# A change to a kernel

A Trainium2 kernel in raw Bass. Each change is traced through the code before it is run; then its result is given, and at the end why.

## The inputs

From the reference program:

~~~python
kernel_name = 'mk_prb_d1_jaxref_r4_4b138d'
~~~

The reference program's inputs, by name, type and shape:

~~~text
L0_attn_x: float32 [2, 4096, 512]
L0_attn_qk_w: float32 [512, 512]
L0_attn_vg_w: float32 [1024, 512]
L0_attn_o_w: float32 [512, 512]
L0_attn_a_w: float32 [16, 512]
L0_attn_b_w: float32 [16, 512]
L0_attn_b_bias: float32 [16]
L0_attn_beta_bias: float32 [16]
L0_attn_A_log: float32 [16]
L0_attn_dt_bias: float32 [16]
L0_attn_q_conv_w: float32 [256, 1, 4]
L0_attn_k_conv_w: float32 [256, 1, 4]
L0_attn_v_conv_w: float32 [512, 1, 4]
L0_ffn_gate_up_packed: int32 [2816, 64]
L0_ffn_gate_up_scales: float16 [4, 2816]
L0_ffn_down_packed: int32 [512, 176]
L0_ffn_down_scales: float16 [11, 512]
~~~

## The kernel

This version passes the check below. Parts that the changes do not touch are left out, as marked.

~~~python
from contextlib import ExitStack
import numpy as np
import concourse.bass as bass
from concourse import mybir
F32 = mybir.dt.float32
F16 = mybir.dt.float16
BF16 = mybir.dt.bfloat16
I32 = mybir.dt.int32
ALU = mybir.AluOpType
ACT = mybir.ActivationFunctionType
AX = mybir.AxisListType
P = 128
NB = 2
C = 512
KB = C // P
H, DK, DV = 16, 16, 32
# ... lines 17 to 22 stand in the diff
NQKV = 8
TAPS = 4
# ... lines 25 to 27 left out
class Counts:
    def __init__(self, nc, ctx, per, credit):
        self.nc, self.ctx, self.per, self.credit = nc, ctx, per, credit
        self.sems, self.now, self.looked_back = {}, {}, set()
        self.apart = (nc.sync, nc.gpsimd)
# ... lines 33 to 36 left out
    def totals(self):
        per = {}
        for (name, where, _), k in self.now.items():
# ... lines 40 to 42 left out
class Pair:
    def __init__(self, cnt, base, off, where):
        self.cnt, self.base, self.off, self.where = cnt, base, off, where
# ... lines 46 to 52 left out
    def done(self, ins, name, n=1):
        ins.then_inc(self.cnt.sem(name), n)
        self.cnt.now[self.key(name)] = self.cnt.now.get(self.key(name), 0) + n
    def need(self, eng, name, k, back=0, apart=False):
        cnt = self.cnt
        if self.where == "prologue":
            eng.wait_ge(cnt.sem(name), k)
            return
        if back:
            cnt.looked_back.add(name)
        per = cnt.per.get(name, 1000)
        rest = (self.off - back) * per + k + (per if name in cnt.credit else 0)
        if cnt.per:
            assert k <= per and (rest >= 1 or isinstance(self.base, int)), (name, k, per, rest)
        if isinstance(self.base, int):
            eng.wait_ge(cnt.sem(name), max(self.base * per + rest, 1))
            return
        eng.wait_ge(cnt.sem(name), self.base * per + max(rest, 1))
        if apart or eng in cnt.apart:
            eng.sem_inc(cnt.sem("carrier"), 1)
    def own(self, eng, name, apart=False):
        self.need(eng, name, self.cnt.now[self.key(name)], apart=apart)
def build(nc, A, out, per, credit):
    NIT = A["x"].shape[1] // P
    scr_a = nc.dram_tensor("scr_a", (NB, NC, CH, H, CH), F32).ap()
    scr_t = nc.dram_tensor("scr_t", (NB, NC, H, CH, CH), F32).ap()
    with ExitStack() as ctx:
        cnt = Counts(nc, ctx, per, credit)
        def sb(name, shape, dt=F32):
            return ctx.enter_context(nc.sbuf_tensor(name, shape, dt))
        wqkv = sb("wqkv", [P, KB, NQKV * P])
# ... lines 84 to 86 left out
        wgu = sb("wgu", [P, KB, 2 * FI])
        wdn = sb("wdn", [P, FM, C])
        cw = sb("cw", [P, NQKV, TAPS])
        ident = sb("ident", [P, P])
        later = sb("later", [P, P])
        upto = sb("upto", [P, P])
# ... lines 93 to 99 stand in the diff
        bias = sb("bias", [P, 2, 2 * H])
        biasS = sb("biasS", [P, 2 * H])
        alog = sb("alog", [P, H])
        negA = sb("negA", [P, H])
        eps = sb("eps", [P, 4])
# ... lines 105 to 107 left out
        inner = sb("inner", [P, FM, NB * P])
        cin = inner[:, :, :].rearrange("p m t -> p (m t)")[:, 0:NQKV * NB * (P + TAPS - 1)].rearrange(
            "p (m b t) -> p m b t", m=NQKV, b=NB)
        halo = sb("halo", [P, NQKV, NB, TAPS - 1])
        qkv = sb("qkv", [P, NQKV, NB * P])
        R = sb("R", [P, NB, H, DV + DK])
        sq = sb("sq", [P, NB, C])
# ... lines 115 to 118 left out
        kt = sb("kt", [P, NB, H * DK])
        knq = sb("knq", [P, NHALF, 2, 2, P])
        kbT = sb("kbT", [P, NHALF, P])
        qtT = sb("qtT", [P, NB, NHALF, P])
# ... lines 123 to 136 stand in the diff
        zz = sb("zz", [P, NB, 2 * H])
        ee = sb("ee", [P, NB, 2 * H])
# ... lines 139 to 141 left out
        ex = sb("ex", [P, NB, 2 * H + NHALF * NC])
# ... lines 143 to 149 left out
        so = sb("so", [P, NB, H])
        ro = sb("ro", [P, NB, H])
        ys = sb("ys", [P, NB])
        yr = sb("yr", [P, NB])
        st = sb("st", [P, NB, 6])
# ... lines 155 to 166 stand in the diff
        for kb in range(KB):
            for q in range(4):
                dq.append((A["gup"][PW * kb:PW * (kb + 1), q * QC:(q + 1) * QC],
                           A["gus"][kb:kb + 1, q * QC:(q + 1) * QC], wgu[:, kb, q * QC:(q + 1) * QC], QC))
        for m in range(FM):
            dq.append((A["dnp"][PW * m:PW * (m + 1), :], A["dns"][m:m + 1, :], wdn[:, m, :], C))
        N_LOAD = 16
        block = ctx.enter_context(nc.Block())
        pro = Pair(cnt, 0, 0, "prologue")
        def run(eng, step):
            step(eng, None, Pair(cnt, 0, 0, "first"), True)
            with eng.Fori(0, NIT - 2) as it:
                t = Pair(cnt, it, 0, "loop")
                step(eng, t, t.next(), True)
            t = Pair(cnt, NIT - 2, 0, "peeled")
# ... lines 182 to 193 stand in the diff
                    n.done(eng.dma_start(xt[:, b, :], A["x"][b, bass.ds((n.number + 1) * P, P), :]), "xl", 16)
            if t:
# ... lines 196 to 201 left out
            n.need(eng, "outd", 16 * NB, back=1)
            for b in range(NB):
                n.done(eng.dma_start(obuf[:, b, :], A["x"][b, bass.ds(n.number * P, P), :]), "xr", 16)
            for b in range(NB):
# ... lines 206 to 208 left out
                for c in range(NC):
                    p0 = (b * NC + c) * H
                    n.done(eng.dma_start(la[p0:p0 + H, :, :], scr_a[b, c].rearrange("j h i -> h j i")), "Al", 16)
            n.need(eng, "T", 1)
# ... lines 213 to 223 stand in the diff
                             (upto[:, :], A["upto"]), (tri[:, :], A["tri"]),
                             (bdmask[:, :], A["bdmask"]), (inch[:, :], A["inch"]),
                             (par[:, :], A["par"]), (shift[:, :], A["shift"]),
                             (cw[:, :, :], A["cw"]),
                             (alog[:, :], A["alog"].broadcast_to([P, H])),
                             (bias[:, 0, :], A["bias1"].broadcast_to([P, 2 * H])),
                             (bias[:, 1, :], A["bias2"].broadcast_to([P, 2 * H])),
# ... lines 231 to 234 left out
                pro.done(eng.dma_start(dst, src), "c0", 16)
            for b in range(NB):
                pro.done(eng.dma_start(xt[:, b, :], A["x"][b, 0:P, :]), "pxl", 16)
            for i, (words, scales, _, w) in enumerate(dq):
                if i >= 2:
                    pro.need(eng, "dq", i - 1)
                for j in range(W):
                    pro.done(eng.dma_start(raw[i % 2][j:P:W, 0:w], words), f"dl{i % 2}", 16)
                pro.done(eng.dma_start(scl[i % 2][:, 0:w], scales.broadcast_to([P, w])), f"dl{i % 2}", 16)
            run(eng, sp_step)
        def pool_step(eng, t, n, more):
            if not n:
                return
            def masked_g(b):
                n.done(eng.tensor_tensor(gm[:, :, :], g[:, b, :].unsqueeze(2).broadcast_to([P, H, CH]),
                                         tri[:, :].unsqueeze(1).broadcast_to([P, H, CH]), ALU.mult), "gm")
            n.need(eng, "g", 1)
            n.need(eng, "S", NB * NC, back=1)
            masked_g(0)
            n.need(eng, "ow", NB, back=1)
            for b in range(NB):
                n.done(eng.tensor_copy(kqn[:, b, 0:H * DK].rearrange("p (h d) -> p h d", d=DK),
                                       g[:, b, :].unsqueeze(2).broadcast_to([P, H, DK])), "gx")
            n.need(eng, "L", 1)
# ... lines 259 to 265 stand in the diff
        @block.gpsimd
        def _(eng):
            for name in sorted(credit):
                eng.sem_inc(cnt.sem(name), per[name])
            pro.need(eng, "c0", 16 * N_LOAD)
            run(eng, pool_step)
        def rsqrt(eng, tile, out_, in_, bias_, name, scale=1.0):
            tile.done(eng.activation(out_, in_, ACT.Ln, bias=bias_, scale=scale), name)
            tile.own(eng, name)
            tile.done(eng.activation(out_, out_, ACT.Exp, scale=-0.5), name)
        def act_step(eng, t, n, more):
            def project(m):
                if not n:
                    return
                n.need(eng, "pj", m + 1)
                if m == 0:
                    n.need(eng, "yd", NB, back=1)
                n.done(eng.activation(cin[:, m, :, TAPS - 1:], PS[:, 4 + m % 2, 0:NB * P].rearrange(
                    "p (b t) -> p b t", b=NB), ACT.Copy), "pcp")
                n.own(eng, "pcp")
                if m == 0:
                    n.need(eng, "halo", 1)
                    n.need(eng, "vT", NB, back=1)
                n.done(eng.activation(qkv[:, m, :].rearrange("p (b t) -> p b t", b=NB), cin[:, m, :, 0:P],
                                      ACT.Copy, scale=cw[:, m, 0:1]), "tap0")
            def ffn(m):
                n.need(eng, "gu", m + 1)
                if m >= 2:
                    n.need(eng, "h", m - 1)
                else:
                    n.need(eng, "h", FM, back=1)
# ... lines 297 to 304 stand in the diff
                                          ACT.Copy), "Ycp")
                    t.done(eng.activation(u[b].rearrange("p (k h s) -> p k h s", k=2, h=HG), XW[:, :, :, 0:DV],
                                          ACT.Copy), "Xcp")
            if n:
                for b in range(NB):
                    n.need(eng, "xT", b + 1)
                    n.need(eng, "gu", FM, back=1)
                    n.done(eng.activation(xnT[:, :, b * P:(b + 1) * P],
                                          PS[:, 4 + b, :].rearrange("p (k t) -> p k t", k=KB), ACT.Copy), "xTcp")
            if t:
                for b in range(NB):
                    t.need(eng, "YT", b + 1)
                    t.need(eng, "ku", NB * NC, back=1)
                    t.done(eng.activation(YT[:, b, :, :].rearrange("p f t -> p (f t)"), PS[:, 6 + b, 0:NHALF * P],
                                          ACT.Copy), "YTcp")
            project(0)
            if n:
                n.need(eng, "zab", 1)
                n.done(eng.activation(ee[:, :, :], zz[:, :, :], ACT.Exp), "e1")
                n.own(eng, "e1")
                n.done(eng.activation(lnz[:, :, :], ee[:, :, 0:H], ACT.Ln, bias=1.0), "ln1")
            for m in range(1, 5):
                project(m)
# ... lines 328 to 342 stand in the diff
                return
            n.need(eng, "cum", NB)
            n.need(eng, "S", NB * NC, back=1)
            n.done(eng.activation(ex[:, :, :].rearrange("p b n -> p (b n)"), PS[:, 2, 0:NB * (2 * H + NHALF * NC)],
                                  ACT.Exp), "gexp")
# ... lines 348 to 354 stand in the diff
            n.need(eng, "go", 1)
            n.need(eng, "o2", NB, back=1)
# ... lines 357 to 359 left out
            n.need(eng, "cv", NQKV)
            n.done(eng.activation(qkv[:, 4:NQKV, :], qkv[:, 4:NQKV, :], ACT.Silu), "sil")
            for b in range(NB):
                n.need(eng, "qkT", b + 1)
                n.need(eng, "oT", b + 1, back=1)
# ... lines 365 to 377 stand in the diff
                    n.need(eng, "gram", b)
                else:
                    n.need(eng, "gram", NB, back=1)
                for e in range(2):
                    n.done(eng.activation(knq[:, :, e, :, :], PS[:, 6, :].rearrange("p (w f t) -> p f w t", w=2,
                                                                                    f=NHALF),
                                          ACT.Copy, scale=par[:, e:e + 1]), "kqcp")
                n.need(eng, "kbT", b + 1)
                n.done(eng.activation(kbT[:, :, :].rearrange("p f t -> p (f t)"), PS[:, 7, 0:NHALF * P], ACT.Copy),
                       "kbcp")
# ... lines 388 to 403 stand in the diff
                n.own(eng, "ysq")
                rsqrt(eng, n, yr[:, b:b + 1], ys[:, b:b + 1], eps[:, 2:3], "yr", scale=1.0 / C)
        @block.scalar
        def _(eng):
            pro.need(eng, "c0", 16 * N_LOAD)
            pro.done(eng.activation(negA[:, :], alog[:, :], ACT.Exp), "pA")
            pro.need(eng, "pmv", 1)
            rsqrt(eng, pro, rst[:, :], mv[:, :, 1], eps[:, 1:2], "prst")
            run(eng, act_step)
        def bc(ap, n):
            return ap.unsqueeze(len(ap.shape)).broadcast_to(list(ap.shape) + [n])
        def ln_stats(eng, tile, name):
            for b in range(NB):
                tile.done(eng.bn_stats(st[:, b, :], xt[:, b, :]), name + "st")
            tile.own(eng, name + "st", apart=True)
# ... lines 419 to 424 left out
        def dequantise(eng):
            for i, (_, _, dst, w) in enumerate(dq):
                pro.need(eng, f"dl{i % 2}", 16 * (W + 1) * (i // 2 + 1))
                def step(ins):
                    pro.done(ins, "dv")
                    pro.own(eng, "dv")
                nb, a, s, q = nib[:, 0:w], t_a[:, 0:w], t_s[:, 0:w], t_g[:, 0:w]
                step(eng.tensor_tensor(nb, raw[i % 2][:, 0:w], shift[:, 0:1].broadcast_to([P, w]),
                                       ALU.logical_shift_right))
                step(eng.tensor_scalar(nb, nb, 15, None, ALU.bitwise_and))
                step(eng.tensor_scalar(s, nb, 8.0, 8.0, ALU.is_ge, ALU.mult))
                step(eng.tensor_tensor(a, nb, s, ALU.subtract))
                step(eng.tensor_scalar(q, a, 4.0, 0.0, ALU.subtract, ALU.max))
                pro.done(eng.tensor_scalar(s, s, -0.125, 0.5, ALU.mult, ALU.add), "dv")
                step(eng.tensor_tensor(q, q, a, ALU.add))
                step(eng.tensor_scalar(a, a, 6.0, 0.0, ALU.subtract, ALU.max))
                step(eng.scalar_tensor_tensor(out=q, in0=a, scalar=2.0, in1=q, op0=ALU.mult, op1=ALU.add))
# ... lines 442 to 449 stand in the diff
                    return
                for k in range(1, TAPS):
                    for mm in (m, m + 1):
                        if k == 1:
                            n.need(eng, "tap0", mm + 1)
                        elif mm == m:
                            n.own(eng, "cva")
                        acc = qkv[:, mm, :].rearrange("p (b t) -> p b t", b=NB)
                        ins = eng.scalar_tensor_tensor(out=acc, in0=cin[:, mm, :, k:k + P], scalar=cw[:, mm, k:k + 1],
                                                       in1=acc, op0=ALU.mult, op1=ALU.add)
                        n.done(ins, "cv" if k == TAPS - 1 else "cva")
            def ffn(m):
                n.need(eng, "sg", m + 1)
                if m == 0:
                    n.own(eng, "halo2")
                n.done(eng.tensor_tensor(inner[:, m, :], sg[:, m % 2, :], PS[:, 4 + m % 2, NB * P:2 * NB * P],
                                         ALU.mult), "h")
            def u_rows(c):
                s = slice(c * CH, (c + 1) * CH)
# ... lines 469 to 480 stand in the diff
                        k = 2 * H + f * NC + c
                        ins = eng.scalar_tensor_tensor(out=S[:, b, f, :], in0=S[:, b, f, :], scalar=ex[:, b, k:k + 1],
                                                       in1=tmp[:, f, :], op0=ALU.mult, op1=ALU.add)
                        t.done(ins, "S" if f == NHALF - 1 else "S0")
                    t.own(eng, "S")
            if n:
                n.need(eng, "yd", NB, back=1)
                n.done(eng.tensor_copy(cin[:, :, :, 0:TAPS - 1], halo[:, :, :, :]), "halo")
                n.need(eng, "ab", 1)
                n.done(eng.tensor_tensor(z[:, :, :], PS[:, 6, 0:NB * 2 * H].rearrange("p (b n) -> p b n", b=NB),
                                         biasS[:, :].unsqueeze(1).broadcast_to([P, NB, 2 * H]), ALU.add), "z0")
                n.own(eng, "z0")
                n.done(eng.tensor_scalar(zz[:, :, :], z[:, :, :], -1.0, None, ALU.mult), "za")
                n.own(eng, "za")
# ... lines 495 to 498 left out
            if n:
# ... lines 500 to 508 left out
                n.own(eng, "g0")
                n.done(eng.tensor_scalar(g[:, :, :], g[:, :, :], G_FLOOR, None, ALU.max), "g")
                n.own(eng, "b0")
                n.done(eng.tensor_scalar(bet[:, :, :], bet[:, :, :], 2.0, None, ALU.mult), "b0")
            for c in range(1, NC):
# ... lines 514 to 519 left out
            if t:
                for b in range(NB):
                    t.need(eng, "sqo", b + 1)
                    t.done(eng.tensor_reduce(so[:, b, :], sq[:, b, :].rearrange("p (h v) -> p h v", v=DV), AX.X,
# ... lines 524 to 540 stand in the diff
                    t.done(eng.tensor_tensor(obuf[:, b, :], obuf[:, b, :], PS[:, b, :], ALU.add), "of")
            if not n:
                return
            for b in range(NB):
# ... lines 545 to 552 stand in the diff
            n.done(eng.tensor_copy(cn[:, :, H:], rr[:, :, H:]), "cf")
            n.done(eng.tensor_tensor(ckb[:, :, :], rr[:, :, H:], bet[:, :, :], ALU.mult), "cf")
            n.done(eng.tensor_tensor(ckg[:, :, :], rr[:, :, H:], ex[:, :, 0:H], ALU.mult), "cf")
            n.own(eng, "cf")
            n.done(eng.tensor_tensor(cqg[:, :, :], cn[:, :, 0:H], ex[:, :, 0:H], ALU.mult), "cf")
            n.done(eng.tensor_tensor(ckt[:, :, :], ckb[:, :, :], ex[:, :, H:2 * H], ALU.mult), "cf")
            n.own(eng, "cf")
            for b in range(NB):
                pq = PS[:, 6 + b, :].rearrange("p (h d) -> p h d", d=DK)
                if b == 0:
                    n.need(eng, "Aw", 16 * NB, back=1)
                    n.need(eng, "Pu", NB, back=1)
                def put(dst, src, coef, name="pr"):
                    n.done(eng.tensor_tensor(dst, src, bc(coef, DK), ALU.mult), name)
                put(kqn[:, b, :].rearrange("p (h d) -> p h d", d=DK), pq, cn[:, b, :])
                put(kbq[:, b, 0:C // 2].rearrange("p (h d) -> p h d", d=DK), pq[:, H:, :], ckb[:, b, :])
# ... lines 569 to 575 stand in the diff
                n.need(eng, "kbT", b + 1)
                def heads(ap):
                    return ap.rearrange("p (f g e i) -> p g f (e i)", f=NHALF, g=4, e=2)
                Gq = PS[:, 0:4, 0:4 * CH].rearrange("p g (f n) -> p g f n", f=NHALF)
                Gk = PS[:, 0:4, 4 * CH:8 * CH].rearrange("p g (f n) -> p g f n", f=NHALF)
                Db = D[:, b, :, :].rearrange("p h i -> p (h i)")
# ... lines 582 to 589 stand in the diff
                w, r = j + 1, CH - 1 - j
                if j:
                    n.own(eng, "su")
                pr = lp[:, 0:r * w].rearrange("p (c i) -> p c i", c=w)
                n.done(eng.tensor_tensor(pr, la[:, j, j + 1:].unsqueeze(1).broadcast_to([P, w, r]),
                                         bc(lt[:, 0:w, j], r), ALU.mult), "su")
                n.own(eng, "su")
                tail = lt[:, 0:w, j + 1:]
                n.done(eng.tensor_tensor(tail, tail, pr, ALU.subtract), "T" if j == CH - 2 else "su")
                if j % 4 == 3 and nf < FM:
                    ffn(nf)
                    nf += 1
            while nf < FM:
                ffn(nf)
                nf += 1
            if more:
                n.need(eng, "xl", 16 * NB)
                ln_stats(eng, n, "mv")
# ... lines 608 to 615 stand in the diff
        def _(eng):
            for i, v in enumerate((1e-6, 1e-5, 1e-6, float(np.finfo(np.float32).eps))):
                pro.done(eng.memset(eps[:, i:i + 1], v), "pz")
            pro.done(eng.memset(halo[:, :, :, :], 0.0), "pz")
            pro.done(eng.memset(S[:, :, :, :], 0.0), "pz")
            pro.need(eng, "c0", 16 * N_LOAD)
            pro.done(eng.tensor_copy(identb[:, :], ident[:, :]), "pn")
            pro.done(eng.tensor_tensor(biasS[:, :], bias[:, 0, :], bias[:, 1, :], ALU.add), "pn")
            pro.own(eng, "pn")
            pro.done(eng.tensor_scalar(negm[:, :], tri[:, :], 1.0, 30000.0, ALU.subtract, ALU.mult), "pn")
            pro.need(eng, "pA", 1)
            pro.done(eng.tensor_scalar(negA[:, :], negA[:, :], -1.0, None, ALU.mult), "pn")
            pro.need(eng, "pxl", 16 * NB)
            ln_stats(eng, pro, "pmv")
            pro.need(eng, "prst", 2)
            ln_apply(eng, pro, "pxn")
            run(eng, dve_step)
        def pe_step(eng, t, n, more):
            def project(m):
                if not n:
                    return
                if m < 2:
                    n.need(eng, "xTcp", NB)
                else:
                    n.need(eng, "pcp", m - 1)
                for kb in range(KB):
                    ins = eng.matmul(PS[:, 4 + m % 2, 0:NB * P], wqkv[:, kb, m * P:(m + 1) * P], xnT[:, kb, :],
                                     start=(kb == 0), stop=(kb == KB - 1))
                n.done(ins, "pj")
            def ffn(m):
                if m < 2:
                    n.need(eng, "pcp", NQKV)
                else:
                    n.need(eng, "h", m - 1)
                if n.where == "first" and m == 0:
                    pro.need(eng, "dq", 4 * KB)
                for w in range(2):
                    for kb in range(KB):
                        ins = eng.matmul(PS[:, 4 + m % 2, w * NB * P:(w + 1) * NB * P],
                                         wgu[:, kb, w * FI + m * P:w * FI + (m + 1) * P], xnT[:, kb, :],
# ... lines 656 to 670 stand in the diff
                    if n.where == "first":
                        pro.need(eng, "pxn", b + 1)
                    else:
                        n.need(eng, "xn", b + 1, back=1)
# ... lines 675 to 678 left out
            if t:
                for b in range(NB):
                    t.need(eng, "Ycp", b + 1)
                    for f in range(NHALF):
                        ins = eng.transpose(PS[:, 6 + b, f * P:(f + 1) * P], Y[:, b, f * P:(f + 1) * P], ident[:, :])
                    t.done(ins, "YT")
            if n:
                n.need(eng, "xTcp", NB)
                if t:
                    t.need(eng, "YTcp", 1)
# ... lines 689 to 693 left out
            project(0)
            for c in range(NC):
                s = slice(c * CH, (c + 1) * CH)
# ... lines 697 to 744 stand in the diff
                        ins = eng.matmul(PS[:, b, :], oT[b][:, kb, :], wo[:, kb, :], start=(kb == 0),
# ... lines 746 to 749 left out
            def log_decay(b):
                n.need(eng, "z0", 1)
# ... lines 752 to 754 left out
                n.done(eng.matmul(PS[:, 6 + b, :], identb[:, :], negm[:, :].unsqueeze(1).broadcast_to([P, H, CH]),
# ... lines 756 to 765 left out
            for b in range(NB):
# ... lines 767 to 769 left out
                for f in range(NHALF):
                    o2 = o + 2 * H + f * NC
                    ins = eng.matmul(PS[:, 2, o2:o2 + NC], kqn[:, b, f * P:(f + 1) * P], inch[:, :], start=True,
# ... lines 773 to 776 left out
            for b in range(NB):
                n.need(eng, "sil", 1)
                n.need(eng, "D", b + 1)
# ... lines 780 to 782 left out
            for b in range(NB):
                n.need(eng, "sil", 2)
                n.need(eng, "of", b + 1, back=1)
# ... lines 786 to 793 stand in the diff
                    n.need(eng, "kqcp", 2 * b)
# ... lines 795 to 797 left out
                n.done(ins, "kqT")
# ... lines 799 to 805 stand in the diff
                    n.need(eng, "vcp", NB, apart=True)
                    n.need(eng, "gs", NB, apart=True)
                else:
                    n.need(eng, "AP", b, apart=True)
                for f in range(NHALF):
                    for c in range(NC):
                        s = slice(c * CH, (c + 1) * CH)
                        for e in range(2):
                            for q in range(4):
                                r = slice(q * 32, (q + 1) * 32)
                                o = PS[s, q, 0:8 * CH].rearrange("p (w n i) -> p w n i", w=2, i=CH)[:, :, 2 * f + e, :]
# ... lines 817 to 829 stand in the diff
        @block.tensor
        def _(eng):
            pro.need(eng, "c0", 16 * N_LOAD)
            pro.need(eng, "pz", 6)
            pro.need(eng, "pn", 4)
            run(eng, pe_step)
    return cnt.totals()
def _constants():
    t = np.arange(P)
    same = (t[:, None] // CH) == (t[None, :] // CH)
    f = np.float32
    hd = t // DK
    return {
        "ident": np.eye(P, dtype=f),
# ... lines 844 to 850 stand in the diff
    }
def _layout(inp):
    a = {k: np.asarray(v) for k, v in inp.items()}
    x = a["L0_attn_x"]
    cwt = np.concatenate([a["L0_attn_q_conv_w"], a["L0_attn_k_conv_w"], a["L0_attn_v_conv_w"]])[:, 0, :]
    vg = a["L0_attn_vg_w"]
    z = np.zeros(H, np.float32)
    return {
        "x": x,
        "wqkv": np.concatenate([a["L0_attn_qk_w"], vg[:C]]).T,
        "wg": vg[C:].T,
        "wab": np.concatenate([a["L0_attn_a_w"], a["L0_attn_b_w"]]).T,
        "wo": a["L0_attn_o_w"].T,
        "cw": cwt.reshape(NQKV, P, TAPS).transpose(1, 0, 2),
        "alog": a["L0_attn_A_log"][None, :],
        "bias1": np.concatenate([a["L0_attn_dt_bias"], a["L0_attn_b_bias"]])[None, :],
# ... lines 867 to 887 left out
~~~

## The check

Each version is built for the chip and then run in the instruction-level simulator with its race detector on. The run must end, and the outputs must be finite and agree with the reference within bounds. A version can fail by a data race, a semaphore race, a deadlock, NaN or inf, wrong values, a read of memory that it has not written, or a refusal by the build. The simulator fills memory that was never written with NaN and refuses most reads of bytes that still belong to an earlier tile. The race detector takes semaphore waits and drains, with what follows from them, as order. Queue order serves between TensorE's matmuls and transposes, except in the row-tile case below; on another engine it does not order a compute instruction's write after an earlier compute instruction's read, whatever the distance. It also counts as data races, when nothing orders them, two engines on one PSUM bank and 32-partition quadrant, reads included; two matmuls from different row tiles of one tiling mode into one bank and quadrant; and two Pool instructions in which different Q7 cores both read or both write the same 16 partitions, the cores being counted from each operand's start partition. A wait on an engine's compute instruction covers its earlier compute instructions. Most reads of SBUF or PSUM bytes last written under another tensor's name are refused, padding included.

## Change 1, to the kernel above

~~~diff
--- before.py
+++ after.py
@@ -17,6 +17,8 @@
 HG = 8
 NHALF = H // HG
 CH = 32
+NR = 4
+PV = 2 * DV
 NC = P // CH
 FI = 1408
 FM = FI // P
@@ -93,7 +95,7 @@
         tri = sb("tri", [P, CH])
         negm = sb("negm", [P, CH], BF16)
         identb = sb("identb", [P, P], BF16)
-        bdmask = sb("bdmask", [P, HG * DV])
+        bdmask = sb("bdmask", [P, PV])
         inch = sb("inch", [P, NC])
         par = sb("par", [P, 2])
         shift = sb("shift", [P, 1], I32)
@@ -123,14 +125,15 @@
         work = sb("work", [P, C])
         gm = work[:, :].rearrange("p (h i) -> p h i", h=H)
         lp = work
-        tmp = work[:, :].rearrange("p (f n) -> p f n", f=NHALF)
+        tmp = work[:, 0:NHALF * PV].rearrange("p (f n) -> p f n", f=NHALF)
         D = sb("D", [P, NB, H, CH])
         la = sb("la", [P, CH, CH])
         lt = sb("lt", [P, CH, CH])
-        bd = sb("bd", [P, NB, H, P])
+        stage = sb("stage", [P, 5 * (FI // 2)])
+        tT = stage[:, 0:NB * H * CH].rearrange("p (b h i) -> p b h i", b=NB, h=H)
         Y = sb("Y", [P, NB, H * DK])
         YT = sb("YT", [P, NB, NHALF, P])
-        S = sb("S", [P, NB, NHALF, HG * DV])
+        S = sb("S", [P, NB, NHALF, PV])
         gs = sb("gs", [P, NB, C])
         sg = sb("sg", [P, 2, NB * P])
         z = sb("z", [P, NB, 2 * H])
@@ -155,12 +158,16 @@
         mv = sb("mv", [P, NB, 2])
         rst = sb("rst", [P, NB])
         PS = ctx.enter_context(nc.psum_tensor("PS", [P, 8, 512], F32))
+        def paired(w, b):
+            o = (w * NB + b) * NHALF * PV
+            return PS[:, 0:NR, o:o + NHALF * PV].rearrange("p r (f n) -> p f r n", f=NHALF)
+        def by_pair(ap):
+            return ap.rearrange("p (f r n) -> p f r n", f=NHALF, r=NR)
         QC = FI // 2
-        bdf = bd[:, :, :, :].rearrange("p b h t -> p (b h t)")
-        raw = [bdf[:, i * QC:(i + 1) * QC].bitcast(I32) for i in range(2)]
-        nib = bdf[:, 2 * QC:3 * QC].bitcast(I32)
-        t_s = bdf[:, 3 * QC:4 * QC]
-        t_a = bdf[:, 4 * QC:5 * QC]
+        raw = [stage[:, i * QC:(i + 1) * QC].bitcast(I32) for i in range(2)]
+        nib = stage[:, 2 * QC:3 * QC].bitcast(I32)
+        t_s = stage[:, 3 * QC:4 * QC]
+        t_a = stage[:, 4 * QC:5 * QC]
         scl = [la[:, :, :].rearrange("p j i -> p (j i)").bitcast(F16)[:, i * QC:(i + 1) * QC] for i in range(2)]
         t_g = lt[:, :, :].rearrange("p j i -> p (j i)")[:, 0:QC]
         dq = []
@@ -182,12 +189,6 @@
             step(eng, t, t.next(), False)
             step(eng, Pair(cnt, NIT - 1, 0, "last"), None, False)
         def sp_step(eng, t, n, more):
-            if t:
-                for b in range(NB):
-                    t.need(eng, "X", b + 1)
-                    for c in range(NC):
-                        s = slice(c * CH, (c + 1) * CH)
-                        t.done(eng.dma_start(bd[s, b, :, s], D[s, b, :, :]), "Pbd", 16)
             if more:
                 n.need(eng, "xT", NB)
                 for b in range(NB):
@@ -213,11 +214,11 @@
             n.done(eng.dma_start(scr_t[:, :, :, :, :].rearrange("b c h j i -> (b c h) (j i)"),
                                  lt[:, :, :].rearrange("p j i -> p (j i)")), "Tw", 16)
             n.need(eng, "Tw", 16)
-            n.need(eng, "Pu", NB, back=1)
+            n.need(eng, "X", 1, back=1)
             for b in range(NB):
                 for c in range(NC):
                     s = slice(c * CH, (c + 1) * CH)
-                    n.done(eng.dma_start(bd[s, b, :, s], scr_t[b, c].rearrange("h j i -> j h i")), "Tbd", 16)
+                    n.done(eng.dma_start(tT[s, b, :, :], scr_t[b, c].rearrange("h j i -> j h i")), "Ttok", 16)
         @block.sync
         def _(eng):
             for dst, src in ((ident[:, :], A["ident"]), (later[:, :], A["later"]),
@@ -259,7 +260,7 @@
             masked_g(1)
             n.need(eng, "Tw", 16, back=1)
             if n.where == "first":
-                pro.need(eng, "bd0", 1)
+                pro.need(eng, "dq", len(dq))
             n.done(eng.memset(lt[:, :, :], 0.0), "lt0")
             n.own(eng, "lt0")
             n.done(eng.memset(lt[:, :, :].rearrange("p j i -> p (j i)")[:, 0:CH * CH:CH + 1], 1.0), "lt0")
@@ -297,8 +298,8 @@
                 n.done(eng.activation(sg[:, m % 2, :], PS[:, 4 + m % 2, 0:NB * P], ACT.Silu), "sg")
             if t:
                 t.need(eng, "Aw", 16 * NB)
-                for b in range(NB):
-                    t.need(eng, "X", b + 1)
+                t.need(eng, "X", 1)
+                for b in range(NB):
                     XW = PS[:, 2 * b:2 * b + 2, 0:HG * (DV + DK)].rearrange("p k (h s) -> p k h s", h=HG)
                     t.need(eng, "YT", b + 1, back=1)
                     t.done(eng.activation(Y[:, b, :].rearrange("p (k h s) -> p k h s", k=2, h=HG), XW[:, :, :, DV:],
@@ -328,15 +329,18 @@
             if t:
                 for b in range(NB):
                     t.need(eng, "Pu", b + 1)
-                    t.done(eng.activation(sq[:, b, :], PS[:, 2 + b, :], ACT.Square), "sqo")
+                    t.done(eng.activation(by_pair(sq[:, b, :]), paired(1, b), ACT.Square), "sqo")
             project(5)
             if t:
-                for b in range(NB):
-                    t.need(eng, "so", b + 1)
-                    rsqrt(eng, t, ro[:, b, :], so[:, b, :], eps[:, 3:4], "ro", scale=1.0 / DV)
-            for b in range(NB):
-                project(6 + b)
-                if t:
+                t.need(eng, "so", NB)
+                rsqrt(eng, t, ro[:, :, :], so[:, :, :], eps[:, 3:4], "ro", scale=1.0 / DV)
+            for m in range(6, NQKV):
+                project(m)
+            if n:
+                ffn(0)
+                ffn(1)
+            if t:
+                for b in range(NB):
                     t.need(eng, "oT", b + 1)
                     t.done(eng.activation(oT[b].rearrange("p k t -> p (k t)"), PS[:, 6 + b, :], ACT.Copy), "oTcp")
             if not n:
@@ -348,7 +352,7 @@
             for b in range(NB):
                 n.need(eng, "L", b + 1)
                 if b == 0:
-                    n.need(eng, "Pbd", 16 * NB * NC, back=1)
+                    n.need(eng, "Pu", NB, back=1)
                 n.done(eng.activation(D[:, b, :, :].rearrange("p h i -> p (h i)"), PS[:, 6 + b, :], ACT.Exp), "D")
             n.need(eng, "cv", 4)
             n.done(eng.activation(qkv[:, 0:4, :], qkv[:, 0:4, :], ACT.Silu), "sil")
@@ -365,13 +369,12 @@
                 n.done(eng.activation(sq[:, b, :], PS[:, 6 + b, :], ACT.Square), "sq")
             for b in range(NB):
                 n.need(eng, "vT", b + 1)
-                n.need(eng, "X", b + 1, back=1)
+                n.need(eng, "X", 1, back=1)
                 n.done(eng.activation(R[:, b, :, 0:DV], PS[:, b, :].rearrange("p (h v) -> p h v", h=H), ACT.Copy),
                        "vcp")
             n.need(eng, "ss", NB)
             rsqrt(eng, n, rr[:, :, :], ss[:, :, :], eps[:, 0:1], "rk")
-            ffn(0)
-            ffn(1)
+            ffn(2)
             for b in range(NB):
                 n.need(eng, "kqT", b + 1)
                 if b:
@@ -388,16 +391,16 @@
                 n.need(eng, "ku", NB * NC, back=1)
                 n.done(eng.activation(qtT[:, b, :, :].rearrange("p f t -> p (f t)"), PS[:, 7, NHALF * P:2 * NHALF * P],
                                       ACT.Copy), "kbcp")
-                ffn(2 + b)
-            for m in range(4, FM):
+                ffn(3 + b)
+            for m in range(5, FM):
                 ffn(m)
             if more:
                 n.need(eng, "mv", 1)
                 rsqrt(eng, n, rst[:, :], mv[:, :, 1], eps[:, 1:2], "rst")
             n.need(eng, "gram", NB)
-            for b in range(NB):
-                n.need(eng, "yd", b + 1)
-                if b:
+            for i, b in enumerate((1, 0)):
+                n.need(eng, "yd", i + 1)
+                if i:
                     n.own(eng, "ysq")
                 n.done(eng.activation(knq[:, :, :, :, :].rearrange("p f e w t -> p (f e w t)")[:, 0:C],
                                       PS[:, 4 + b, :], ACT.Square, accum_out=ys[:, b:b + 1]), "ysq")
@@ -442,8 +445,6 @@
                 step(eng.tensor_tensor(q, q, s, ALU.mult))
                 pro.done(eng.tensor_tensor(dst, q, scl[i % 2][:, 0:w], ALU.mult), "dq")
                 pro.own(eng, "dq")
-            pro.done(eng.memset(bdf[:, :], 0.0), "bd0")
-            pro.own(eng, "bd0")
         def dve_step(eng, t, n, more):
             def conv(m):
                 if not n:
@@ -469,12 +470,14 @@
                 for b in range(NB):
                     t.need(eng, "YS", NB * c + b + 1)
                     t.need(eng, "Xcp", b + 1)
-                    t.done(eng.tensor_tensor(u[b][s, :], u[b][s, :], PS[s, b, :], ALU.subtract), "u")
+                    ub = by_pair(u[b][s, :])
+                    t.done(eng.tensor_tensor(ub, ub, paired(0, b)[s], ALU.subtract), "u")
             def state(c):
                 for b in range(NB):
                     t.need(eng, "ku", NB * c + b + 1)
-                    t.done(eng.tensor_tensor(tmp[:, :, :], PS[:, b, :].rearrange("p (f n) -> p f n", f=NHALF),
-                                             bdmask[:, :].unsqueeze(1).broadcast_to([P, NHALF, HG * DV]), ALU.mult),
+                    t.done(eng.tensor_tensor(tmp[:, :, :], PS[:, 6 + b, 0:NHALF * PV].rearrange("p (f n) -> p f n",
+                                                                                              f=NHALF),
+                                             bdmask[:, :].unsqueeze(1).broadcast_to([P, NHALF, PV]), ALU.mult),
                            "tm")
                     t.own(eng, "tm")
                     for f in range(NHALF):
@@ -524,17 +527,25 @@
                                              ALU.add), "so")
             conv(4)
             if t:
-                for b in range(NB):
-                    t.need(eng, "ro", 2 * (b + 1))
-                    oh = sq[:, b, :].rearrange("p (h v) -> p h v", v=DV)
-                    t.done(eng.tensor_tensor(oh, PS[:, 2 + b, :].rearrange("p (h v) -> p h v", v=DV),
-                                             bc(ro[:, b, :], DV), ALU.mult), "o1")
+                t.need(eng, "ro", 2)
+                for b in range(NB):
+                    for f in range(NHALF):
+                        hs = slice(f * HG, (f + 1) * HG)
+                        oh = sq[:, b, hs.start * DV:hs.stop * DV].rearrange("p (r e v) -> p r e v", r=NR, e=2)
+                        rb = bc(ro[:, b, hs].rearrange("p (r e) -> p r e", e=2), DV)
+                        ins = eng.tensor_tensor(oh, PS[:, 0:NR, (NB + b) * NHALF * PV + f * PV:][:, :, 0:PV].rearrange(
+                            "p r (e v) -> p r e v", e=2), rb, ALU.mult)
+                        t.done(ins, "o1" if f == NHALF - 1 else "o1a")
                     t.own(eng, "o1")
                     t.need(eng, "gs", NB)
                     t.done(eng.tensor_tensor(sq[:, b, :], sq[:, b, :], gs[:, b, :], ALU.mult), "o2")
             conv(6)
+            if n and n.where == "first":
+                dequantise(eng)
             if n:
                 n.done(eng.tensor_copy(halo[:, :, :, :], cin[:, :, :, P:]), "halo2")
+                ffn(0)
+                ffn(1)
             if t:
                 for b in range(NB):
                     t.need(eng, "ow", b + 1)
@@ -545,8 +556,6 @@
                 n.need(eng, "sq", b + 1)
                 n.done(eng.tensor_reduce(ss[:, b, :], sq[:, b, :].rearrange("p (h d) -> p h d", d=DK), AX.X,
                                          ALU.add), "ss")
-            if n.where == "first":
-                dequantise(eng)
             n.need(eng, "rk", 2)
             n.need(eng, "gexp", 1)
             n.done(eng.tensor_scalar(cn[:, :, 0:H], rr[:, :, 0:H], float(DK) ** -0.5, None, ALU.mult), "cf")
@@ -569,7 +578,7 @@
                 put(kbq[:, b, C // 2:].rearrange("p (h d) -> p h d", d=DK), pq[:, 0:H, :], cqg[:, b, :])
                 put(kt[:, b, :].rearrange("p (h d) -> p h d", d=DK), pq[:, H:, :], ckt[:, b, :])
                 put(R[:, b, :, DV:], pq[:, H:, :], ckg[:, b, :], "prod")
-                ffn(b)
+            ffn(2)
             for b in range(NB):
                 n.need(eng, "gram", b + 1)
                 n.need(eng, "D", b + 1)
@@ -582,8 +591,10 @@
                 n.done(eng.tensor_tensor(heads(kbq[:, b, :]), Gk, heads(Db), ALU.mult), "A")
                 n.own(eng, "A")
                 n.done(eng.tensor_tensor(heads(Db), Gq, heads(Db), ALU.mult), "AP")
-                ffn(2 + b)
-            nf = 4
+                ffn(3 + b)
+            ffn(5)
+            ffn(6)
+            nf = 7
             n.need(eng, "lt0", 2)
             n.need(eng, "Al", 16 * NB * NC)
             for j in range(CH - 1):
@@ -608,8 +619,8 @@
                 n.need(eng, "rst", 2)
                 ln_apply(eng, n, "xn")
             n.need(eng, "xr", 16 * NB)
-            for b in range(NB):
-                n.need(eng, "yr", 2 * (b + 1))
+            for i, b in enumerate((1, 0)):
+                n.need(eng, "yr", 2 * (i + 1))
                 n.done(eng.scalar_tensor_tensor(out=obuf[:, b, :], in0=PS[:, 4 + b, :], scalar=yr[:, b:b + 1],
                                                 in1=obuf[:, b, :], op0=ALU.mult, op1=ALU.add), "yo")
         @block.vector
@@ -656,15 +667,17 @@
                                          start=(kb == 0), stop=(kb == KB - 1))
                 n.done(ins, "gu")
             if t:
-                for b in range(NB):
-                    t.need(eng, "Tbd", 16 * NB * NC)
-                    if b == 0:
-                        t.need(eng, "AP", NB)
-                    for h in range(H):
-                        w = DV + DK
-                        ins = eng.matmul(PS[:, 2 * b + h // HG, (h % HG) * w:(h % HG + 1) * w], bd[:, b, h, :],
-                                         R[:, b, h, :], start=True, stop=True)
-                    t.done(ins, "X")
+                t.need(eng, "Ttok", 16 * NB * NC, apart=True)
+                t.need(eng, "AP", NB, apart=True)
+                w = DV + DK
+                for k in range(NR):
+                    for hh in range(HG):
+                        for r in range(NR):
+                            b, h, c = r // NHALF, (r % NHALF) * HG + hh, (r - k) % NC
+                            s = slice(c * CH, (c + 1) * CH)
+                            ins = eng.matmul(PS[s, r, hh * w:(hh + 1) * w], tT[s, b, h, :], R[s, b, h, :],
+                                             start=True, stop=True, skip_group_check=True)
+                t.done(ins, "X")
             if n:
                 n.need(eng, "yo", NB, back=1)
                 for b in range(NB):
@@ -697,48 +710,59 @@
                 if t:
                     for b in range(NB):
                         if c:
-                            t.need(eng, "S", NB * (c - 1) + b + 1)
+                            t.need(eng, "S", NB * (c - 1) + b + 1, apart=True)
                         else:
-                            t.need(eng, "YTcp", b + 1)
-                            t.need(eng, "Xcp", NB)
-                        for f in range(NHALF):
-                            ins = eng.matmul(PS[s, b, f * HG * DV:(f + 1) * HG * DV], YT[:, b, f, s], S[:, b, f, :],
-                                             start=True, stop=True, skip_group_check=True)
-                        t.done(ins, "YS")
-                    for b in range(NB):
-                        for f in range(NHALF):
-                            eng.matmul(PS[s, 2 + b, f * HG * DV:(f + 1) * HG * DV], qtT[:, b, f, s], S[:, b, f, :],
-                                       start=(f == 0), stop=False, skip_group_check=True)
+                            t.need(eng, "YTcp", b + 1, apart=True)
+                            t.need(eng, "Xcp", NB, apart=True)
+                        for w, rows in enumerate((YT, qtT)):
+                            for f in range(NHALF):
+                                for r in range(NR):
+                                    q = slice(r * 32, (r + 1) * 32)
+                                    ins = eng.matmul(paired(w, b)[s, f, r, :], rows[q, b, f, s], S[q, b, f, :],
+                                                     start=(w + b + f == 0), stop=(w == 0), skip_group_check=True)
+                            if w == 0:
+                                t.done(ins, "YS")
                 project(c + 1)
                 if t:
                     for b in range(NB):
-                        t.need(eng, "u", NB * c + b + 1)
+                        t.need(eng, "u", NB * c + b + 1, apart=True)
+                        if n and c + b == 0:
+                            n.need(eng, "z0", 1, apart=True)
                         for f in range(NHALF):
-                            ins = eng.matmul(PS[:, b, f * HG * DV:(f + 1) * HG * DV], kt[s, b, f * P:(f + 1) * P],
-                                             u[b][s, f * HG * DV:(f + 1) * HG * DV], start=True, stop=True,
-                                             skip_group_check=True)
+                            for r in range(NR):
+                                ins = eng.matmul(PS[r * 32:(r + 1) * 32, 6 + b, f * PV:(f + 1) * PV],
+                                                 kt[s, b, f * P + r * 32:f * P + (r + 1) * 32],
+                                                 u[b][s, (f * NR + r) * PV:(f * NR + r + 1) * PV], start=True,
+                                                 stop=True, skip_group_check=True)
                         t.done(ins, "ku")
             if t:
                 for b in range(NB):
-                    t.need(eng, "Pbd", 16 * NB * NC)
-                    for h in range(H):
-                        ins = eng.matmul(PS[:, 2 + b, h * DV:(h + 1) * DV], bd[:, b, h, :],
-                                         u[b][:, h * DV:(h + 1) * DV], start=False, stop=(h == H - 1),
-                                         skip_group_check=True)
+                    for k in range(NR):
+                        for f in range(NHALF):
+                            for e in range(2):
+                                for r in range(NR):
+                                    h, c = f * HG + 2 * r + e, (r - k) % NC
+                                    s = slice(c * CH, (c + 1) * CH)
+                                    ins = eng.matmul(paired(1, b)[s, f, r, e * DV:(e + 1) * DV], D[s, b, h, :],
+                                                     u[b][s, h * DV:(h + 1) * DV], start=False,
+                                                     stop=True, skip_group_check=True)
                     t.done(ins, "Pu")
             project(5)
-            for b in range(NB):
-                project(6 + b)
-                if t:
+            for m in range(6, NQKV):
+                project(m)
+            if n:
+                ffn(0)
+                ffn(1)
+            if t:
+                t.need(eng, "S", NB * NC)
+                for b in range(NB):
                     t.need(eng, "o2", b + 1)
-                    if n and b == 0:
-                        n.need(eng, "z0", 1)
                     for m in range(KB):
                         ins = eng.transpose(PS[:, 6 + b, m * P:(m + 1) * P], sq[:, b, m * P:(m + 1) * P],
                                             ident[:, :])
                     t.done(ins, "oT")
             if t:
-                t.need(eng, "S", NB * NC)
+                t.need(eng, "o2", NB)
                 for b in range(NB):
                     t.need(eng, "oTcp", b + 1)
                     for kb in range(KB):
@@ -786,8 +810,7 @@
                 for m in range(4):
                     ins = eng.transpose(PS[:, b, m * P:(m + 1) * P], qkv[:, 4 + m, b * P:(b + 1) * P], ident[:, :])
                 n.done(ins, "vT")
-            ffn(0)
-            ffn(1)
+            ffn(2)
             for b in range(NB):
                 n.need(eng, "prod", NB)
                 if b:
@@ -799,7 +822,7 @@
                 for m in range(4):
                     ins = eng.transpose(PS[:, 7, m * P:(m + 1) * P], kbq[:, b, m * P:(m + 1) * P], ident[:, :])
                 n.done(ins, "kbT")
-                ffn(2 + b)
+                ffn(3 + b)
                 n.need(eng, "kqcp", 2 * (b + 1), apart=True)
                 n.need(eng, "kbcp", 2 * (b + 1), apart=True)
                 if b == 0:
@@ -817,13 +840,14 @@
                                 ins = eng.matmul(o, kbT[r, f, s], knq[r, f, e, :, s], start=True, stop=True,
                                                  skip_group_check=True)
                 n.done(ins, "gram")
-            for m in range(4, FM):
+            for m in range(5, FM):
                 ffn(m)
-            n.need(eng, "h", FM)
             if n.where == "first":
                 pro.need(eng, "dq", len(dq))
-            for b in range(NB):
+            for b in (1, 0):
                 for m in range(FM):
+                    if b == 1 and m in (0, FM - 1):
+                        n.need(eng, "h", FM - 1 if m == 0 else FM)
                     ins = eng.matmul(PS[:, 4 + b, :], inner[:, m, b * P:(b + 1) * P], wdn[:, m, :],
                                      start=(m == 0), stop=(m == FM - 1))
                 n.done(ins, "yd")
@@ -844,7 +868,7 @@
         "later": (same & (t[:, None] > t[None, :])).astype(f),
         "upto": (same & (t[:, None] <= t[None, :])).astype(f),
         "tri": ((t[:, None] % CH) <= np.arange(CH)[None, :]).astype(f),
-        "bdmask": (hd[:, None] == np.arange(HG * DV)[None, :] // DV).astype(f),
+        "bdmask": ((hd[:, None] % 2) == np.arange(PV)[None, :] // DV).astype(f),
         "inch": ((t[:, None] // CH) == np.arange(NC)[None, :]).astype(f),
         "par": ((hd[:, None] % 2) == np.arange(2)[None, :]).astype(f),
         "shift": ((t[:, None] % W) * 4).astype(np.int32),
~~~

### Trace

1. The hunks, in the diff's order.
 - Constants: `NR = 4`, `PV = 64`. `bdmask` becomes [P,64]; `tmp` is 128 columns of `work`; `S` is [P,2,2,64].
 - `bd` goes. `stage` (3520 floats) takes over its dequantise scratch, and `tT` views its first 1024.
 - `paired(w,b)` views banks 0-3 at column (2w+b)*128; `by_pair` gives the matching SBUF view.
 - SP: the `Pbd` copies go. `Tbd` becomes `Ttok` into `tT`, behind `X` of the previous tile.
 - Pool: `bd0` becomes `dq` complete.
 - ACT: one `X` wait; `sqo` reads `paired(1,b)`; one `ro` pair; `ffn(0)`, `ffn(1)` move before the `oT` copies; D waits on `Pu`; `yd` is consumed in order b=1, 0.
 - DVE: `u` reads `paired(0,b)[s]`; `state` reads bank 6+b; `o1` is split by f; `dequantise` and `ffn` move earlier; `yd` order is reversed.
 - PE: X, YS, the query product, ku and Pu use 32-row tiles; wo waits, `ffn` places and down-projection order change.
 - `bdmask` constant: parity of the head.

2. Are the scratch bytes safe? `raw[0]` and `raw[1]` cover 0-1407 of `stage`, `tT` covers 0-1023. `Ttok` DMAs follow `Tw`, which follows the solve `T` on DVE, and `dequantise` is earlier on DVE with an `own` after each `dq`. In later tiles `X` with back=1 covers PE's reads of `tT`. All 128 partitions of `tT` (s by b, h) are written by the 8 DMAs, 16*NB*NC = 128, before X waits on `Ttok` 128. This closes.

3. Can the moved dequantise deadlock the first tile? PE `ffn(0)` in "first" waits for `dq` 16. DVE runs `dequantise` after `conv(6)` and before its `ffn(0)`, so it needs `ab` from PE and `ln1` and `tap0` from ACT, all issued before those engines' `ffn(0)`, and the `dl` loads. SP issues those loads before `run` and needs only earlier `dq`. Pool then gets its full `dq` before its `lt` memset. No cycle is seen.

4. Does `ffn(0)` overwrite `cin` too soon, since `inner` shares its bytes? DVE copies `cin[..., P:]` to `halo` first, and `ffn(0)` has `n.own(eng, "halo2")`. `conv(6)` has waited for `tap0` 8, so ACT's tap reads are done. The DVE conv reads precede the halo copy, and the wait on the latter covers them. Closed.

5. X: `PS[s, r, hh*48...]`, with b,h from r and c = (r-k)%4. At k=0, r=0 gives c=0; k=1, r=0 gives c=3. Columns reach 384, inside a bank. Row tile c always writes quadrant c, so a given bank and quadrant is met by one row tile only. Each address gets its own start matmul, whose columns are read as plain values. Head (r%2)*8+hh in bank r matches `XW = PS[:, 2b:2b+2]`. Sound.

6. Flags of YS and the query product: `start=(w + b + f == 0)`. For c=0 and bank r, the first matmul (w=0,b=0,f=0) clears the bits of bank r, quadrant 0, and the seven others go to other columns: 64, then 256 and 320 (w=1,b=0), then 128, 192, 384, 448. The Trainium skill's page on PSUM says a matmul without `first_mm` overwrites where the bit is clear, so these columns take fresh values. Pu later adds to columns 256-511, whose bits are set. The values are right. The question left is who else touches these banks meanwhile.

7. Does DVE's `u` read stand clear of PE's writes? PE's loop per c and b is: w=0 matmuls into `paired(0,b)[s]`, then `t.done(ins, "YS")` under `if w == 0`, then w=1 matmuls into `paired(1,b)[s]`. For c=0, b=0 the w=0 writes are at banks 0-3, partitions 0-31, columns 0-127, and YS becomes 1. With no wait between, PE writes banks 0-3, partitions 0-31, columns 256-383. DVE in `u_rows(0)` needs `YS` = NB*0+0+1 = 1 and `Xcp` 1, then reads `paired(0,0)[0:32]`: banks 0-3, partitions 0-31, columns 0-127. Same four banks, same quadrant, different columns.

8. Could another wait order the pair? YS value 1 covers only the w=0 matmuls and those before. The w=1 matmuls carry no increment of their own and sit behind it. PE then passes to b=1, whose waits at c=0 are `YTcp` 2 and `Xcp` 2, from ACT. Neither depends on `u`. PE's first wait on `u` comes after `project(1)`, behind all the w=1 and b=1 writes. So the w=1, b=0 matmuls and all of b=1 are unordered with the DVE read. The PSUM page states that a TensorE write against a VectorE read in one bank × quadrant collides even at disjoint columns. Before the change, b=0 YS sat in bank 0 alone, and the query product went to banks 2 and 3, so the same early signal was harmless.

9. Middle trip c=2: YS 5 releases the read of partitions 64-95 in banks 0-3, while w=1 writes the same quadrant. Last trip c=3: YS 7, same with 96-127. The second read (b=1, YS 8) also races with w=1, b=1. It repeats in every tile.

10. Pu brings another exposure: at c=3 the w=1, b=1 matmul in bank 0 used row tile 0, and Pu at k=1, r=0 uses row tile 3 on the same bank and quadrant. The `u` 8 wait covers only w=0 there, and no printed wait covers w=1. It comes later than step 7.

11. ku: bank 6+b, output quadrant r, row tile c. Between c and c+1 PE waits for `S`, which follows `ku`, so row tiles are kept apart. At c=0 bank 6 held `YT`, covered by `YTcp`, and the `ab` product read for `z0`, which is waited for. Closed. `o1` and wo: `o2` 2 is waited for before banks 0 and 1 are overwritten.

12. Operand forms: `paired(1,b)` has partition plus three dims, and all PSUM reads are by ACT or DVE, fp32; nothing illegal appears. Forecast: a bank conflict at the first `u` read, present on every schedule since nothing orders it, with step 10 as a second race of the same class. Values would otherwise be expected to hold.

Verdict before the run: it fails with a data race (chance of passing: 4 in 100).

### Result

The version failed with a data race.

~~~text
PsumBankConflict: PSUM bank conflict (core 0): DVE READ(PS) and the earlier PE WRITE(PS) both use PSUM bank 0, partitions 0-31, and nothing orders them: the earlier instruction is PE instruction #515 and engine DVE is only synchronized with PE instructions through #498.
Prior Instruction I-3720 :  PE Matmult out=[dt.float32@PS_set+384:[[4096, 32], [1, 64]]] in=[dt.float32@S_set+128:[[256, 32], [1, 64]], dt.float32@qtT_set+256:[[512, 32], [1, 32]]] start_tensor_calc=False stop_tensor_calc=False tile_size=(32, 32) tile_position=(0, 0) 
Current Instruction I-2103 : DVE TensorTensor wait:S[s_Xcp]>=R[DVE_tmp_2100] out=[dt.float32@kbq_set:[[1024, 32], [1, 512]]] in=[dt.float32@kbq_set:[[1024, 32], [1, 512]], dt.float32@PS_set:[[4096, 32], [64, 2], [512, 4], [1, 64]]] op=AluOpType.subtract  update:S[s_u]++1
~~~

## Trying a fix

Steps 7 and 8 found this: #515 is `w=1`, `b=1`, column 384, seventeen matmuls past `YS` 1 at #498. Both signals must cover both writes. The same slip stands at `Pu` 1: `sqo` reads banks 0-3 while `Pu` of `b=1` still writes them.

~~~diff
--- before.py
+++ after.py
@@ -329,5 +329,5 @@
             if t:
                 for b in range(NB):
-                    t.need(eng, "Pu", b + 1)
+                    t.need(eng, "Pu", NB)
                     t.done(eng.activation(by_pair(sq[:, b, :]), paired(1, b), ACT.Square), "sqo")
             project(5)
@@ -469,5 +469,5 @@
                 s = slice(c * CH, (c + 1) * CH)
                 for b in range(NB):
-                    t.need(eng, "YS", NB * c + b + 1)
+                    t.need(eng, "YS", NB * (c + 1))
                     t.need(eng, "Xcp", b + 1)
                     ub = by_pair(u[b][s, :])
@@ -721,6 +721,5 @@
                                     ins = eng.matmul(paired(w, b)[s, f, r, :], rows[q, b, f, s], S[q, b, f, :],
                                                      start=(w + b + f == 0), stop=(w == 0), skip_group_check=True)
-                            if w == 0:
-                                t.done(ins, "YS")
+                        t.done(ins, "YS")
                 project(c + 1)
                 if t:
~~~

Each `u` read now follows all of its chunk's `YS` and query matmuls, and PE's wait for `u` 8 then also parts them from `Pu`'s row tiles, closing step 10. `sqo` follows both `Pu` groups. `YS` stays at 8 a tile and `Pu` at 2. PE's `S` waits are met by the preceding `state(c)`, so no cycle appears. What remains is a hidden fault in left-out lines or in the moved `ffn` work, which looks modest. Chance of passing: 82 in 100.

The patched version passed the check.

The run confirms that with the three edits the program passes the check; it was not run on a chip. The patch cures the fault. It gives up `u` of b=0 overlapping the query products and b=1's matmuls, and `sqo` of b=0 overlapping `Pu` of b=1, which the shared banks forbid. The `sqo` hunk was not tested alone. The forecast's order of `state(c)` likely holds, but its calls are in left-out lines.

## Why change 1 failed

The deciding rule, in the checker's terms and on the Trainium skill's PSUM page, is bank × quadrant: a TensorE write against a VectorE or ScalarE read collides even at disjoint columns. Before the change b=1 used other banks than b=0, for `Pu` and `sqo` as well, and the query products used other banks than the `YS` products, so a signal per b sufficed. By that page, overlap on a chip raises an error and can corrupt the read, so a chip is exposed too.

The trace in hindsight. The forecast was right. Steps 7 and 8 decided it, and step 8's "all of b=1" includes the named write. The first result settles the first `u` read; that run did not reach the later trips in step 9 or step 10's row-tile exposure before `Pu`. In the patched version the wait for `u` 8 also covers the last w=1 matmuls, which closes step 10. The trace missed a further exposure, which the first run did not reach either: `Pu` 1 let ACT read `paired(1, 0)` in banks 0-3 while PE wrote the b=1 products there. The patched version makes ACT wait for `Pu` 2.

To carry over. When a change spreads several products over the same PSUM banks at different columns, check for each semaphore that releases a reader which matmuls issued after its increment write that bank and quadrant, later loop trips included. Each of them must be ordered either before the read or, by a wait that follows from the read, after it.
